# A change to a kernel

A Trainium2 kernel in raw Bass. Each change is traced through the code before it is run; then its result is given, and at the end why.

## The inputs

The reference program's inputs, by name, type and shape:

~~~text
x: float32 [4096, 128]
adj: float32 [4096, 4096]
L0_gnn_kernel: float32 [128, 128]
L0_gnn_bias: float32 [128]
L0_gnn_beta: float32 [4096]
L1_gnn_W: float32 [128, 256]
L1_gnn_b: float32 [128]
L2_gnn_W: float32 [128, 128]
L2_gnn_b: float32 [128]
L2_gnn_gamma: float32 [128]
L2_gnn_beta: float32 [128]
L3_gnn_W_self: float32 [128, 128]
L3_gnn_W_neigh: float32 [128, 128]
~~~

## The kernel

This version passes the check below. Parts that the changes do not touch are left out, as marked.

~~~python
from contextlib import ExitStack
import concourse.bass as bass
from concourse import mybir
NODES, FEATURES, LAYERS = 4096, 128, 4
P = 128
QUADRANTS, QUAD = 4, 32
CHUNK = 512
CHUNKS = NODES // CHUNK
TILE_COLUMNS = 512
TILES = NODES // TILE_COLUMNS
QUAD_COLUMNS = TILE_COLUMNS // QUADRANTS
GROUPS = CHUNK // QUAD
BLOCKS = NODES // P
PAIRS = BLOCKS // 2
TILE_PAIRS = PAIRS // TILES
ROW_BLOCKS = CHUNK // P
QUARTERED = [0, 1, 2, 4, 5, 6]
QUARTERS = len(QUARTERED)
FIRST_RING = 4
SPLIT_RING, NATIVE_RING = 6, 2
RING = SPLIT_RING + NATIVE_RING
PART_RING = 3
SPLIT = [1, 2, 3, 4, 6, 7, 8, 9, 11, 12, 13, 14]
SPLITS = len(SPLIT)
VECTOR_LOW = {3: 5, 12: 14}
GPSIMD_LOW = [n for n in SPLIT if n not in VECTOR_LOW]
NATIVE = [n for n in range(PAIRS) if n not in SPLIT]
DEGREE, CONCAT, BATCHNORM, SAGE = range(4)
OPERANDS_AFTER = {7: (0, 1), 11: (2, 3), 14: (4, 5)}
FIRST_OPERANDS = [(0, 1), (2, 3), (4, 5, 6)]
HIGH_BEFORE, HIGH_AFTER = (1, 2, 3), [(), (4,), (6, 7), (8,), (9, 11), (12,), (13,), (14,)]
TURNED_BEFORE, TURNED_AFTER = (5, 8), [(), (8,), (9,), (10, 11), (12,), (13,), (14,), (15,)]
EPS = 1e-5
SLOPE = 0.2
LOAD = 16 * QUADRANTS
LOOPS = 16 * (1 + ROW_BLOCKS)
CONSTANTS = 16 * 9
def is_number(value):
    return isinstance(value, int)
def slot_of(layer, n):
    if layer == 0:
        return n % FIRST_RING
    if n in SPLIT:
        return SPLIT.index(n) % SPLIT_RING
    return SPLIT_RING + NATIVE.index(n) % NATIVE_RING
def gnn_layers(nc, x, adj, w_degree, bias_degree, self_loop, w_concat, bias_concat, w_batch, bias_batch,
               gamma, shift_batch, w_self, w_neighbour, out):
    f32, f32r = mybir.dt.float32, mybir.dt.float32r
    ACT, ALU, AXIS = mybir.ActivationFunctionType, mybir.AluOpType, mybir.AxisListType
    ds = bass.ds
    adj_tiles = adj.rearrange("(c g r) (t q f) -> c t q r g f", g=GROUPS, r=QUAD, q=QUADRANTS, t=TILES)
    x_by_chunk = x.rearrange("(c q b j) d -> c q j b d", q=QUADRANTS, b=ROW_BLOCKS, j=QUAD)
    loops_by_block = self_loop.rearrange("(c q b j) -> b c q j", q=QUADRANTS, b=ROW_BLOCKS, j=QUAD)
    out_by_chunk = out.rearrange("(c q b j) d -> c q j b d", q=QUADRANTS, b=ROW_BLOCKS, j=QUAD)
    with ExitStack() as ctx:
        def sbuf(name, shape, dtype=f32):
            return ctx.enter_context(nc.sbuf_tensor(name, shape, dtype))
        def psum(name, shape):
            return ctx.enter_context(nc.psum_tensor(name, shape, f32))
        def sem(name):
            return ctx.enter_context(nc.semaphore(name))
        raw = sbuf("raw", [P, TILES, GROUPS, QUAD_COLUMNS])
        turned = sbuf("turned", [P, RING, 2, CHUNK])
        high = sbuf("high", [P, PART_RING, 2, CHUNK], f32r)
        low = sbuf("low", [P, PART_RING, 2, CHUNK], f32r)
        x_rows = sbuf("x_rows", [P, BLOCKS, FEATURES])
        x_blocks = sbuf("x_blocks", [P, BLOCKS, FEATURES])
        x_high = sbuf("x_high", [P, SPLITS, 2, FEATURES], f32r)
        x_low = sbuf("x_low", [P, SPLITS, 2, FEATURES], f32r)
        x_chunk = sbuf("x_chunk", [P, ROW_BLOCKS, FEATURES])
# ... lines 71 to 126 left out
        def half_of(t):
            return halves[QUARTERED.index(t) % 2 if t in QUARTERED else 2]
        def quarter_of(t):
            return quarters[QUARTERED.index(t) % 2]
# ... lines 131 to 138 left out
        pair_turned, pair_used = sem("pair_turned"), sem("pair_used")
# ... lines 140 to 158 left out
        def _(sp):
            def load(layer, c, t):
                k = CHUNKS * layer + c
                if not (is_number(k) and k == 0):
                    if layer == DEGREE or is_number(c) and c == 0 and layer == CONCAT:
                        sp.wait_ge(tile_summed, TILES * (k - 1) + t + 1)
                    else:
                        sp.wait_ge(pair_turned, PAIRS * (k - 1) + TILE_PAIRS * (t + 1))
                for q in (0, 2, 1, 3):
                    lanes = slice(QUAD * q, QUAD * (q + 1))
                    if is_number(c):
                        source = adj_tiles[c, t, q]
                    else:
                        source = adj_tiles[ds(c, 1), t, q].rearrange("a r g f -> (a r) g f")
                    sp.dma_start(raw[lanes, t, :, :], source).then_inc(tile_loaded[t], 16)
            def store(c):
                sp.wait_ge(x_normed, CHUNKS * SAGE + c + 1)
                for q in range(QUADRANTS):
                    if is_number(c):
                        target = out_by_chunk[c, q]
                    else:
                        target = out_by_chunk[ds(c, 1), q].rearrange("a j b d -> (a j) b d")
                    sp.dma_start(target, x_rows[QUAD * q:QUAD * (q + 1), ds(ROW_BLOCKS * c, ROW_BLOCKS), :],
                                 ).then_inc(stored, 16)
# ... lines 183 to 197 left out
            sp.wait_ge(stored, 16 * QUADRANTS * CHUNKS)
        @block.gpsimd
        def _(pool):
            nc.gpsimd.memset(ident[:, :], 0.0).then_inc(bits_made, 1)
            nc.gpsimd.memset(fold[:, :, :], 0.0).then_inc(bits_made, 1)
            pool.wait_ge(bits_made, 2)
            nc.gpsimd.affine_select(out=ident[:, :], in_=ident[:, :], compare_op=ALU.not_equal, fill=1.0,
                                    base=0, pattern=[[-1, P]], channel_multiplier=1).then_inc(identity_made, 1)
            pool.wait_ge(identity_made, 1)
            nc.gpsimd.memset(ones[:, :], 1.0).then_inc(ones_made, 1)
            quadrants = ident[:, :].rearrange("p (q j) -> p q j", q=QUADRANTS)
            for q in range(QUADRANTS):
                nc.gpsimd.tensor_tensor(fold[:, :, :], fold[:, :, :],
                                        quadrants[:, q:q + 1, :].to_broadcast([P, QUADRANTS, QUAD]),
                                        ALU.add).then_inc(identity_made, 1)
                pool.wait_ge(identity_made, q + 2)
            def fold_half(c, t):
                pool.wait_ge(tile_loaded[t], LOAD * (c + 1))
                if t in QUARTERED:
                    i = QUARTERED.index(t)
                    if not (is_number(c) and c == 0 and i < 2):
                        pool.wait_ge(quarter_folded, QUARTERS * c + i - 1)
                elif not (is_number(c) and c == 0 and t < TILES // 2):
                    pool.wait_ge(tile_summed, TILES * c + t - TILES // 2 + 1)
                nc.gpsimd.tensor_tensor(half_of(t), raw[:, t, :, 0:QUAD_COLUMNS // 2],
                                        raw[:, t, :, QUAD_COLUMNS // 2:QUAD_COLUMNS],
                                        ALU.add).then_inc(half_folded, 1)
            def fold_quarter(c, t):
                i = QUARTERED.index(t)
                pool.wait_ge(half_folded, TILES * c + t + 1)
                if i >= 2:
                    pool.wait_ge(tile_summed, TILES * c + QUARTERED[i - 2] + 1)
                elif not (is_number(c) and c == 0):
                    pool.wait_ge(tile_summed, TILES * (c - 1) + QUARTERED[i - 2] + 1)
                nc.gpsimd.tensor_tensor(quarter_of(t), half_of(t)[:, :, 0:QUAD_COLUMNS // 4],
                                        half_of(t)[:, :, QUAD_COLUMNS // 4:QUAD_COLUMNS // 2],
                                        ALU.add).then_inc(quarter_folded, 1)
            def fold_tile(c, t):
                fold_half(c, t)
                if t - 1 in QUARTERED:
                    fold_quarter(c, t - 1)
            def low_part(layer, c, n):
                s = SPLIT.index(n)
                pool.wait_ge(high_ready, SPLITS * (CHUNKS * (layer - 1) + c) + s + 1)
                nc.gpsimd.tensor_tensor(low[:, s % PART_RING], turned[:, slot_of(layer, n)],
                                        high[:, s % PART_RING].bitcast(f32),
                                        ALU.subtract).then_inc(low_ready, 1)
            def low_operand(layer, n):
                s = SPLIT.index(n)
                pool.wait_ge(operand_high, PAIRS * (layer - 1) + n + 1)
                nc.gpsimd.tensor_tensor(x_low[:, s], x_rows[:, 2 * n:2 * n + 2, :], x_high[:, s].bitcast(f32),
                                        ALU.subtract).then_inc(operand_low, 1)
            def add_residual(m):
                pool.wait_ge(leaky_done, m + 1)
                rows = summed[m % 3][:, :, :]
                nc.gpsimd.tensor_tensor(rows, rows, x_rows[:, ROW_BLOCKS * m:ROW_BLOCKS * (m + 1), :],
                                        ALU.add).then_inc(residual_added, 1)
            def low_operands(layer, *chunks):
                for n in SPLIT:
                    if n // TILE_PAIRS in chunks:
                        low_operand(layer, n)
            for t in range(TILES):
                fold_tile(0, t)
            with pool.Fori(1, CHUNKS - 1) as c:
# ... lines 262 to 267 left out
            pool.wait_ge(constants_loaded, CONSTANTS)
            nc.gpsimd.tensor_tensor(w3_self[:, :], w3_self[:, :], ident[:, :], ALU.add).then_inc(self_made, 1)
            for layer in range(1, LAYERS):
                if layer - 1 != BATCHNORM:
                    for n in GPSIMD_LOW:
                        low_part(layer, 0, n)
                        if n == 11:
                            low_operands(layer, CHUNKS - 1)
                else:
                    for n in HIGH_BEFORE:
                        if n in GPSIMD_LOW:
                            low_part(layer, 0, n)
                    add_residual(0)
                    add_residual(1)
                    for m in range(CHUNKS):
                        if m + 2 < CHUNKS:
                            add_residual(m + 2)
                        low_operands(layer, m)
                        for n in HIGH_AFTER[m]:
                            if n in GPSIMD_LOW:
                                low_part(layer, 0, n)
                with pool.Fori(1, CHUNKS - 1) as c:
                    for n in GPSIMD_LOW:
                        low_part(layer, c, n)
                for n in GPSIMD_LOW:
                    low_part(layer, CHUNKS - 1, n)
                    if layer < BATCHNORM and n in OPERANDS_AFTER:
                        low_operands(layer + 1, *OPERANDS_AFTER[n])
                if layer < BATCHNORM:
                    low_operands(layer + 1, CHUNKS - 2)
        @block.scalar
        def _(act):
            def lanes(q):
                return slice(QUAD * q, QUAD * (q + 1))
            act.wait_ge(tile_loaded[1], LOAD)
            for b in range(ROW_BLOCKS):
                act.dma_start(new[CHUNKS * b:CHUNKS * (b + 1), 2, :].rearrange("c (q j) -> c q j", q=QUADRANTS),
                              loops_by_block[b]).then_inc(loops_loaded, 16)
            act.dma_start(w1, w_concat).then_inc(loops_loaded, 16)
            def load_constants():
                loads = [(w0[:, :], w_degree), (w2[:, :], w_batch), (w3_self[:, :], w_self),
                         (w3_neighbour[:, :], w_neighbour),
                         (bias0[:, 0, :], bias_degree.partition_broadcast(P)),
                         (bias1[:, 0, :], bias_concat.partition_broadcast(P))]
                loads += [(to[:, :], a.rearrange("(p a) -> p a", a=1))
                          for to, a in ((bias2, bias_batch), (gamma2, gamma), (beta2, shift_batch))]
                assert CONSTANTS == 16 * len(loads)
                for to, a in loads:
                    act.dma_start(to, a).then_inc(constants_loaded, 16)
            def high_part(layer, c, n):
                s = SPLIT.index(n)
                k = CHUNKS * layer + c
                act.wait_ge(pair_turned, PAIRS * k + n + 1)
                if s >= PART_RING:
                    act.wait_ge(pair_used, PAIRS * k + SPLIT[s - PART_RING] + 1)
                elif not (is_number(k) and k == CHUNKS):
                    act.wait_ge(pair_used, PAIRS * (k - 1) + SPLIT[s - PART_RING] + 1)
                nc.scalar.activation(high[:, s % PART_RING], turned[:, slot_of(layer, n)],
                                     ACT.Copy).then_inc(high_ready, 1)
            def copy_agg(layer, c, parity):
                e = CHUNKS * layer + c
                act.wait_ge(pair_used, PAIRS * (e + 1))
                by_block = agg[:, ds(parity, 1), :].rearrange("p a (q b j) -> p (a b) q j", q=QUADRANTS, b=ROW_BLOCKS)
                if layer == BATCHNORM:
                    to = all_agg_t[:, ds(c, 1), :].rearrange("p a (b q j) -> p (a b) q j", q=QUADRANTS, b=ROW_BLOCKS)
                else:
                    to = agg_t[:, :].rearrange("p (b q j) -> p b q j", q=QUADRANTS, b=ROW_BLOCKS)
                nc.scalar.activation(to, by_block, ACT.Copy).then_inc(agg_copied, 1)
            def stage_chunk(layer, c):
                e = CHUNKS * layer + c
                if layer == DEGREE:
                    if is_number(c) and c == 0:
                        act.wait_ge(identity_made, 1)
                    else:
                        act.wait_ge(loops_added, c)
                else:
                    before = 0 if layer == CONCAT else CHUNKS
                    if is_number(c) and c == 0 and layer == CONCAT:
                        act.wait_ge(loops_added, CHUNKS)
                    else:
                        act.wait_ge(chunk_turned, before + c)
                    act.wait_ge(x_normed, e - CHUNKS + 1)
                nc.scalar.activation(x_chunk[:, :, :], x_rows[:, ds(ROW_BLOCKS * c, ROW_BLOCKS), :],
                                     ACT.Copy).then_inc(chunk_staged, 1)
                if layer == DEGREE:
                    for b in range(ROW_BLOCKS):
                        made = nc.scalar.activation(loops[:, b, :], ident[:, :], ACT.Copy,
                                                    scale=loop_rows[:, ds(ROW_BLOCKS * c + b, 1)])
                    made.then_inc(loops_made, 1)
            def copy_chunk_t(layer, c):
                n = (0 if layer == CONCAT else CHUNKS) + c
                act.wait_ge(chunk_turned, n + 1)
                act.wait_ge(y_done, CHUNKS * layer + c)
                nc.scalar.activation(x_chunk_t[:, :], x_turned[:, :], ACT.Copy).then_inc(chunk_t_copied, 1)
            def copy_degrees(c):
                act.wait_ge(degree_done, c + 1)
                for q in range(QUADRANTS):
                    done = nc.scalar.activation(row_degrees[lanes(q), :],
                                                sums[lanes(q), ROW_BLOCKS * q:ROW_BLOCKS * (q + 1)], ACT.Copy)
                done.then_inc(degree_copied, 1)
            def by_degree(layer, c):
                inverse = inv_looped if layer == DEGREE else inv_degree
                if layer == DEGREE:
                    act.wait_ge(inv_ready, c + 1)
                act.wait_ge(y_done, CHUNKS * layer + c + 1)
                for b in range(ROW_BLOCKS):
                    at = b if layer == DEGREE else ds(ROW_BLOCKS * c + b, 1)
                    scale = inverse[:, b:b + 1] if layer == DEGREE else inverse[:, at]
                    done = nc.scalar.activation(new[:, b, :], y_rows[:, b, :], ACT.Copy, scale=scale)
                done.then_inc(y_scaled, 1)
            def root(layer, c, parity=0):
                act.wait_ge(var_ready, CHUNKS * layer + c + 1)
                nc.scalar.activation(std[:, parity, :], var_eps[:, parity, :], ACT.Sqrt).then_inc(std_ready, 1)
            def normalize(layer, c, rows, parity=0):
                act.wait_ge(norm_ready, CHUNKS * layer + c + 1)
                for b in range(ROW_BLOCKS):
                    to = x_rows[:, ds(ROW_BLOCKS * c + b, 1), :].rearrange("p a d -> p (a d)")
                    done = nc.scalar.activation(to, rows[:, b, :], ACT.Identity, scale=rstd[:, parity, b:b + 1],
                                                bias=minus_mean[:, parity, b:b + 1])
                done.then_inc(x_normed, 1)
            def high_operands(layer, *chunks):
                for m in chunks:
                    act.wait_ge(x_normed, CHUNKS * (layer - 1) + m + 1)
                    act.wait_ge(pair_used, PAIRS * (CHUNKS * layer - 1) + TILE_PAIRS * (m + 1))
                    for n in range(TILE_PAIRS * m, TILE_PAIRS * (m + 1)):
                        to = x_high[:, SPLIT.index(n)] if n in SPLIT else x_blocks[:, 2 * n:2 * n + 2, :]
                        nc.scalar.activation(to, x_rows[:, 2 * n:2 * n + 2, :], ACT.Copy).then_inc(operand_high, 1)
            for m in range(CHUNKS):
# ... lines 396 to 412 left out
                stage_chunk(DEGREE, c)
                copy_degrees(c - 1)
                by_degree(DEGREE, c - 1)
                root(DEGREE, c - 1)
                normalize(DEGREE, c - 1, new)
            copy_agg(DEGREE, CHUNKS - 2, 0)
            stage_chunk(DEGREE, CHUNKS - 1)
            copy_degrees(CHUNKS - 2)
            by_degree(DEGREE, CHUNKS - 2)
            high_operands(CONCAT, *FIRST_OPERANDS[0])
            root(DEGREE, CHUNKS - 2)
            high_operands(CONCAT, *FIRST_OPERANDS[1])
            normalize(DEGREE, CHUNKS - 2, new)
            high_operands(CONCAT, *FIRST_OPERANDS[2])
            def chunk(layer, c, before):
                first = is_number(c) and c == 0
                last = is_number(c) and not first and layer < BATCHNORM
                last_c = CHUNKS - 1 if first else c - 1
                root_at, norm_at = (11, 12) if before == DEGREE else (9, 11)
                for n in SPLIT:
                    high_part(layer, c, n)
                    if n == 2:
                        copy_agg(before, last_c, 1 if first else (c + 1) % 2)
                        if layer in (CONCAT, SAGE):
                            stage_chunk(layer, c)
                    if n == 6 and before == DEGREE:
                        copy_degrees(last_c)
                    if n == 6 and before in (DEGREE, SAGE):
                        by_degree(before, last_c)
                    if n == root_at and before != BATCHNORM:
                        root(before, last_c)
                    if n == norm_at and before != BATCHNORM:
                        normalize(before, last_c, new)
                    if n == norm_at and first:
                        high_operands(layer, CHUNKS - 1)
                    if last and n in OPERANDS_AFTER:
                        high_operands(layer + 1, *OPERANDS_AFTER[n])
                if layer in (CONCAT, SAGE):
                    copy_chunk_t(layer, c)
                if last:
                    high_operands(layer + 1, CHUNKS - 2)
            for layer in (CONCAT, BATCHNORM):
                chunk(layer, 0, layer - 1)
                with act.Fori(1, CHUNKS - 1) as c:
                    chunk(layer, c, layer)
                chunk(layer, CHUNKS - 1, layer)
            high_part(SAGE, 0, HIGH_BEFORE[0])
            copy_agg(BATCHNORM, CHUNKS - 1, 1)
            for n in HIGH_BEFORE[1:]:
                high_part(SAGE, 0, n)
            act.wait_ge(bn_var_ready, 1)
            nc.scalar.activation(bn_std[:, :], bn_var_eps[:, :], ACT.Sqrt).then_inc(bn_std_ready, 1)
            def copy_h(m):
                act.wait_ge(h_done, m + 1)
                nc.scalar.activation(summed[m % 3][:, :, :], h_rows[:, m % 2], ACT.Copy).then_inc(h_copied, 1)
# ... lines 468 to 470 left out
            for m in range(CHUNKS):
# ... lines 472 to 475 left out
                if m + 3 < CHUNKS:
                    copy_h(m + 3)
                for n in HIGH_AFTER[m]:
                    high_part(SAGE, 0, n)
            stage_chunk(SAGE, 0)
            copy_chunk_t(SAGE, 0)
            with act.Fori(1, CHUNKS) as c:
                chunk(SAGE, c, SAGE)
            copy_agg(SAGE, CHUNKS - 1, 1)
            by_degree(SAGE, CHUNKS - 1)
            root(SAGE, CHUNKS - 1)
            normalize(SAGE, CHUNKS - 1, new)
        @block.vector
        def _(dve):
            def turn(layer, c, n):
                k = CHUNKS * layer + c
                t, at = n // TILE_PAIRS, 2 * QUAD * (n % TILE_PAIRS)
                if n % TILE_PAIRS == 0:
                    dve.wait_ge(tile_loaded[t], LOAD * (k + 1))
                if layer == DEGREE:
                    if not (is_number(k) and k == 0 and n < FIRST_RING):
                        dve.wait_ge(pair_used, PAIRS * k + n - FIRST_RING + 1)
                else:
                    ring, kind = (SPLIT_RING, SPLIT) if n in SPLIT else (NATIVE_RING, NATIVE)
                    i = kind.index(n)
                    if i >= ring:
                        dve.wait_ge(pair_used, PAIRS * k + kind[i - ring] + 1)
                    elif is_number(k) and k == CHUNKS:
                        if slot_of(layer, n) < FIRST_RING:
                            dve.wait_ge(pair_used, PAIRS * k - FIRST_RING + slot_of(layer, n) + 1)
                    else:
                        dve.wait_ge(pair_used, PAIRS * (k - 1) + kind[i - ring] + 1)
                nc.vector.transpose(turned[:, slot_of(layer, n)].rearrange("p b (g r) -> p g b r", g=GROUPS),
                                    raw[:, t, :, at:at + 2 * QUAD].rearrange("p g (b j) -> p g b j", b=2),
                                    ).then_inc(pair_turned, 1)
            def low_part(layer, c, n):
                s = SPLIT.index(n)
                dve.wait_ge(high_ready, SPLITS * (CHUNKS * (layer - 1) + c) + s + 1)
                nc.vector.tensor_tensor(low[:, s % PART_RING], turned[:, slot_of(layer, n)],
                                        high[:, s % PART_RING].bitcast(f32),
                                        ALU.subtract).then_inc(vector_low_ready, 1)
            def sum_tile(c, t):
                dve.wait_ge(pair_turned, PAIRS * c + TILE_PAIRS * (t + 1))
                if t in QUARTERED:
                    dve.wait_ge(quarter_folded, QUARTERS * c + QUARTERED.index(t) + 1)
                else:
                    dve.wait_ge(half_folded, TILES * c + t + 1)
                if t == 0 and not is_number(c):
                    dve.wait_ge(rows_summed, c)
                nc.vector.tensor_reduce(row_parts[:, :, t], quarter_of(t) if t in QUARTERED else half_of(t),
                                        AXIS.X, ALU.add).then_inc(tile_summed, 1)
            def sum_rows(c):
                dve.wait_ge(tile_summed, TILES * (c + 1))
                if not is_number(c):
                    dve.wait_ge(degree_done, c)
                nc.vector.tensor_reduce(row_sums[:, :], row_parts[:, :, :], AXIS.X, ALU.add).then_inc(rows_summed, 1)
            statistics_steps, refine_steps = 2, 4
            norm_steps = statistics_steps + refine_steps
# ... lines 534 to 537 left out
            def stepper(base):
                done = [0]
                def step(instruction):
                    done[0] += 1
                    instruction.then_inc(vector_step, 1)
                    dve.wait_ge(vector_step, base + done[0])
                return step, done
            def row_statistics(rows, step, parity=0):
                for b in range(ROW_BLOCKS):
                    last = nc.vector.bn_stats(stats[:, parity, b, :], rows[:, b, :])
                step(last)
            def row_variances(step, parity=0):
                nc.vector.memset(var_eps[:, parity, :], EPS)
                for b in range(ROW_BLOCKS):
                    last = nc.vector.bn_aggr(mean_var[:, parity, b, :], stats[:, parity, b, :])
                step(last)
                nc.vector.tensor_tensor(var_eps[:, parity, :], mean_var[:, parity, :, 1], var_eps[:, parity, :],
                                        ALU.add).then_inc(var_ready, 1)
            def refine(step, r, root_of, square, scratch):
                step(nc.vector.reciprocal(r, root_of))
                step(nc.vector.scalar_tensor_tensor(out=scratch, in0=r, scalar=-0.5, in1=square,
                                                    op0=ALU.mult, op1=ALU.mult))
                step(nc.vector.tensor_tensor(scratch, scratch, r, ALU.mult))
                step(nc.vector.scalar_tensor_tensor(out=r, in0=scratch, scalar=1.5, in1=r,
                                                    op0=ALU.add, op1=ALU.mult))
            def norm_factors(e, step, parity=0):
                dve.wait_ge(std_ready, e + 1)
                refine(step, rstd[:, parity, :], std[:, parity, :], var_eps[:, parity, :], newton[:, parity, :])
                nc.vector.scalar_tensor_tensor(out=minus_mean[:, parity, :], in0=mean_var[:, parity, :, 0],
                                               scalar=-1.0, in1=rstd[:, parity, :], op0=ALU.mult,
                                               op1=ALU.mult).then_inc(norm_ready, 1)
            def epilogue(layer, c):
# ... lines 570 to 572 left out
                def invert():
                    blocks = ds(ROW_BLOCKS * c, ROW_BLOCKS)
                    dve.wait_ge(degree_copied, c + 1)
                    step(nc.vector.tensor_tensor(degree[:, :], row_degrees[:, :], loop_rows[:, blocks], ALU.add))
                    nc.vector.reciprocal(inv_looped[:, :], degree[:, :]).then_inc(inv_ready, 1)
                    dve.wait_ge(inv_ready, c + 1)
                    step(nc.vector.tensor_scalar(degree[:, :], row_degrees[:, :], 1.0, None, ALU.max))
                    step(nc.vector.reciprocal(inv_degree[:, blocks], degree[:, :]))
                def combine():
                    if layer == DEGREE:
# ... lines 583 to 587 left out
                        step(nc.vector.tensor_tensor(new[:, :, :], new[:, :, :], rows, ALU.add))
                    elif layer == CONCAT:
                        dve.wait_ge(y_done, e + 1)
                        nc.vector.tensor_tensor(new[:, :, :], y_rows,
# ... lines 592 to 594 left out
                        step(nc.vector.scalar_tensor_tensor(out=new[:, :, :], in0=new[:, :, :], scalar=0.0,
                                                            in1=rows, op0=ALU.max, op1=ALU.add))
                    elif layer == BATCHNORM:
                        dve.wait_ge(y_done, e + 1)
                        nc.vector.bn_stats(bn_stats[:, ds(c, 1), :].rearrange("p a n -> p (a n)"),
# ... lines 600 to 603 left out
                def statistics():
                    if layer == SAGE:
                        dve.wait_ge(y_read, e + 1)
                    if layer != BATCHNORM:
                        row_statistics(new, step)
                def variances():
                    if layer != BATCHNORM:
                        row_variances(step)
                def factors():
                    if layer != BATCHNORM:
                        norm_factors(e, step)
                        assert done[0] == steps_of[layer], (layer, done[0])
                return (invert if layer == DEGREE else None), combine, statistics, variances, factors
            def chunk(layer, c, before, last_c):
                invert, *parts = epilogue(before, last_c) if before is not None else [None]
                at = (9, 10, 11, 12)
                for n in range(PAIRS):
                    turn(layer, c, n)
                    if before == DEGREE and n in (1, 3):
                        sum_tile(last_c, TILES - 2 + n // TILE_PAIRS)
                        if n == 3:
                            sum_rows(last_c)
                    if n == at[0] - 2 and invert:
                        invert()
                    if n in at and parts:
                        parts[at.index(n)]()
                    for pair, after in VECTOR_LOW.items():
                        if layer != DEGREE and n == after:
                            low_part(layer, c, pair)
                    if layer == DEGREE and n >= 5 and n % TILE_PAIRS == 1:
                        sum_tile(c, n // TILE_PAIRS - 2)
# ... lines 635 to 640 left out
            for layer in (CONCAT, BATCHNORM):
                chunk(layer, 0, layer - 1, CHUNKS - 1)
                with dve.Fori(1, CHUNKS) as c:
                    chunk(layer, c, layer, c - 1)
            for n in range(TURNED_BEFORE[0]):
                turn(SAGE, 0, n)
            _, combine, _, _, _ = epilogue(BATCHNORM, CHUNKS - 1)
# ... lines 648 to 654 left out
            step(nc.vector.tensor_tensor(bn_mean[:, :], bias2[:, :], bn_mean[:, :], ALU.subtract))
            turn(SAGE, 0, TURNED_BEFORE[0])
            dve.wait_ge(bn_std_ready, 1)
            refine(step, bn_rstd[:, :], bn_std[:, :], bn_var_eps[:, :], bn_newton[:, :])
# ... lines 659 to 662 left out
            step(nc.vector.tensor_tensor(bn_shift[:, :], bn_shift[:, :], beta2[:, :], ALU.add))
            nc.vector.tensor_scalar(shift_diag, ident[:, :], bn_shift[:, 0:1], None, ALU.mult,
                                    ).then_inc(shift_ready, 1)
            dve.wait_ge(scale_spread, 1)
            nc.vector.tensor_tensor(w2_scaled, sums[:, 0:FEATURES], w2[:, :], ALU.mult).then_inc(weights_scaled, 1)
            def leaky(m):
                dve.wait_ge(h_copied, m + 1)
                rows = summed[m % 3][:, :, :]
                nc.vector.scalar_tensor_tensor(out=rows, in0=h_rows[:, m % 2], scalar=SLOPE, in1=rows,
                                               op0=ALU.mult, op1=ALU.max).then_inc(leaky_done, 1)
            def chunk_statistics(m):
                dve.wait_ge(residual_added, m + 1)
                row_statistics(summed[m % 3], step, m % 2)
                row_variances(step, m % 2)
            for n in range(TURNED_BEFORE[0] + 1, TURNED_BEFORE[1]):
                turn(SAGE, 0, n)
            leaky(0)
            leaky(1)
            low_part(SAGE, 0, 3)
            chunk_statistics(0)
            for m in range(CHUNKS):
                norm_factors(CHUNKS * BATCHNORM + m, step, m % 2)
                if m + 2 < CHUNKS:
                    leaky(m + 2)
                if m + 1 < CHUNKS:
                    chunk_statistics(m + 1)
                for n in TURNED_AFTER[m]:
                    turn(SAGE, 0, n)
            low_part(SAGE, 0, 12)
            assert first_step[BATCHNORM] + done[0] == first_step[SAGE], done[0]
            with dve.Fori(1, CHUNKS) as c:
                chunk(SAGE, c, SAGE, c - 1)
            for part in epilogue(SAGE, CHUNKS - 1)[1:]:
                part()
        @block.tensor
        def _(pe):
            def multiply(layer, c, n):
                k = CHUNKS * layer + c
                first = is_number(c) and c == 0
                into = agg[:, 0, :] if first else agg[:, ds(c % 2, 1), :].rearrange("p a n -> p (a n)")
                if layer == DEGREE or n not in SPLIT:
                    operands = x_blocks
                    if first and layer == DEGREE:
                        operands = x_rows
                        if n % TILE_PAIRS == 0:
                            pe.wait_ge(rows_loaded[n // TILE_PAIRS], LOAD)
                    elif first and layer > DEGREE:
                        pe.wait_ge(operand_high, PAIRS * (layer - 1) + n + 1)
                    pe.wait_ge(pair_turned, PAIRS * k + n + 1)
                    for b in range(2):
                        last = nc.tensor.matmul(into, operands[:, 2 * n + b, :], turned[:, slot_of(layer, n), b, :],
                                                start=n == 0 and b == 0, stop=n == PAIRS - 1 and b == 1)
                else:
                    s = SPLIT.index(n)
                    if first:
                        pe.wait_ge(operand_low, SPLITS * (layer - 1) + s + 1)
                    pe.wait_ge(high_ready, SPLITS * (k - CHUNKS) + s + 1)
                    for b in range(2):
                        for part in (x_high[:, s], x_low[:, s]):
                            nc.tensor.matmul(into, part[:, b, :], high[:, s % PART_RING, b, :],
                                             start=False, stop=False)
                    if n in GPSIMD_LOW:
                        pe.wait_ge(low_ready, len(GPSIMD_LOW) * (k - CHUNKS) + GPSIMD_LOW.index(n) + 1)
                    else:
                        pe.wait_ge(vector_low_ready, len(VECTOR_LOW) * (k - CHUNKS) + list(VECTOR_LOW).index(n) + 1)
                    for b in range(2):
                        last = nc.tensor.matmul(into, x_high[:, s, b, :], low[:, s % PART_RING, b, :],
                                                start=False, stop=False)
                last.then_inc(pair_used, 1)
            def place_loops():
                pe.wait_ge(loops_loaded, LOOPS)
                pe.wait_ge(identity_made, 1)
                nc.tensor.transpose(sums[:, 0:BLOCKS], loops_raw,
                                    ident[0:BLOCKS, 0:BLOCKS]).then_inc(loops_placed, 1)
            def own_rows(layer, c):
                if layer == DEGREE:
                    into = agg[:, ds(c % 2, 1), :].rearrange("p a (q b j) -> p (a b) q j", q=QUADRANTS, b=ROW_BLOCKS)
                    if is_number(c) and c == 0:
                        pe.wait_ge(identity_made, 1 + QUADRANTS)
                        pe.wait_ge(ones_made, 1)
                        for a in range(2):
                            last = nc.tensor.transpose(x_turned[:, FEATURES * a:FEATURES * (a + 1)],
                                                       w1[:, FEATURES * a:FEATURES * (a + 1)], ident[:, :])
                        last.then_inc(w1_turned, 1)
                    pe.wait_ge(loops_made, c + 1)
                    for b in range(ROW_BLOCKS):
                        last = nc.tensor.matmul(into[:, b], x_chunk[:, b, :],
                                                loops[:, b, :].rearrange("p (q j) -> p q j", q=QUADRANTS),
                                                start=False, stop=False)
                    last.then_inc(loops_added, 1)
                elif layer != BATCHNORM:
                    pe.wait_ge(chunk_staged, CHUNKS * (1 if layer == CONCAT else 2) + c + 1)
                    before = (0 if layer == CONCAT else CHUNKS) + c
                    if not (is_number(before) and before == 0):
                        pe.wait_ge(chunk_t_copied, before)
                    else:
                        pe.wait_ge(w1_copied, 1)
                    for b in range(ROW_BLOCKS):
                        last = nc.tensor.transpose(x_turned[:, P * b:P * (b + 1)], x_chunk[:, b, :], ident[:, :])
                    last.then_inc(chunk_turned, 1)
            def weights(layer, c):
                e = CHUNKS * layer + c
                if layer == DEGREE:
                    pe.wait_ge(rows_summed, c + 1)
                    nc.tensor.matmul(sums[:, 0:GROUPS], fold[:, :, :].rearrange("p u j -> p (u j)"), row_sums[:, :],
                                     start=True, stop=True).then_inc(degree_done, 1)
                pe.wait_ge(agg_copied, e + 1)
                if is_number(e) and e > 0 and c == CHUNKS - 1 and layer == SAGE:
                    pe.wait_ge(y_read, e)
                if layer in (CONCAT, SAGE):
                    pe.wait_ge(chunk_t_copied, (0 if layer == CONCAT else CHUNKS) + c + 1)
                if layer == BATCHNORM:
                    last = nc.tensor.matmul(y[:, :], w2[:, :], all_agg_t[:, ds(c, 1), :].rearrange("p a n -> p (a n)"),
                                            start=True, stop=True)
                for b in range(ROW_BLOCKS if layer != BATCHNORM else 0):
                    cols = slice(P * b, P * (b + 1))
                    if layer == DEGREE:
                        last = nc.tensor.matmul(y[:, cols], agg_t[:, cols], w0[:, :], start=True, stop=True)
                    elif layer == CONCAT:
                        nc.tensor.matmul(y[:, cols], x_chunk_t[:, cols], w1_t[:, 0, :], start=True, stop=False)
                        last = nc.tensor.matmul(y[:, cols], agg_t[:, cols], w1_t[:, 1, :], start=False, stop=True)
                    else:
                        nc.tensor.matmul(y_self[:, cols], x_chunk_t[:, cols], w3_self[:, :], start=True, stop=True)
                        last = nc.tensor.matmul(y[:, cols], agg_t[:, cols], w3_neighbour[:, :], start=True, stop=True)
                last.then_inc(y_done, 1)
            def chunk(layer, c, before, last_c):
                for n in range(PAIRS):
                    multiply(layer, c, n)
                    if is_number(c) and c == 0 and layer == DEGREE and n == 7:
                        place_loops()
                    if before is not None and n == (3 if before == DEGREE else 1):
                        weights(before, last_c)
                    if n == 12:
                        own_rows(layer, c)
            def batch_normed(m):
                if m >= 2:
                    pe.wait_ge(leaky_done, m - 1)
                for b in range(ROW_BLOCKS):
                    cols = slice(P * b, P * (b + 1))
                    nc.tensor.matmul(h[:, m % 2, cols], ones[:, :], shift_diag, start=True, stop=False)
                    last = nc.tensor.matmul(h[:, m % 2, cols], all_agg_t[:, m, cols], w2_scaled,
                                            start=False, stop=True)
                last.then_inc(h_done, 1)
            for layer in (DEGREE, CONCAT, BATCHNORM):
                chunk(layer, 0, layer - 1 if layer else None, CHUNKS - 1)
# ... lines 808 to 829 left out
_INS = ["x", "adj", "L0_gnn_kernel", "L0_gnn_bias", "L0_gnn_beta", "L1_gnn_W", "L1_gnn_b", "L2_gnn_W", "L2_gnn_b",
        "L2_gnn_gamma", "L2_gnn_beta", "L3_gnn_W_self", "L3_gnn_W_neigh"]
def kernel(**inputs):
# ... lines 833 to 837 left out
    for name in _INS:
        a = np.ascontiguousarray(inputs[name])
        arrays[f"in_{name}"] = a
        args.append(nc.dram_tensor(f"in_{name}", a.shape, mybir.dt.from_np(a.dtype), kind="ExternalInput").ap())
    args.append(nc.dram_tensor("out", (NODES, FEATURES), mybir.dt.float32, kind="ExternalOutput").ap())
# ... lines 843 to 845 left out
~~~

## The check

Each version is built for the chip and then run in the instruction-level simulator with its race detector on. The run must end, and the outputs must be finite and agree with the reference within bounds. A version can fail by a data race, a semaphore race, a deadlock, NaN or inf, wrong values, a read of memory that it has not written, or a refusal by the build. The simulator fills memory that was never written with NaN and refuses most reads of bytes that still belong to an earlier tile.

## Change 1, to the kernel above

~~~diff
--- before.py
+++ after.py
@@ -17,19 +17,21 @@
 QUARTERED = [0, 1, 2, 4, 5, 6]
 QUARTERS = len(QUARTERED)
 FIRST_RING = 4
-SPLIT_RING, NATIVE_RING = 6, 2
+SPLIT_RING, NATIVE_RING = 5, 3
 RING = SPLIT_RING + NATIVE_RING
-PART_RING = 3
-SPLIT = [1, 2, 3, 4, 6, 7, 8, 9, 11, 12, 13, 14]
+SPLIT = [1, 2, 4, 5, 7, 8, 10, 11, 13, 14, 15]
 SPLITS = len(SPLIT)
-VECTOR_LOW = {3: 5, 12: 14}
+SPLIT_SLOTS = [0, 1, 2, 3, 4, 0, 1, 2, 3, 4, 2]
+NATIVE_SLOTS = [0, 1, 2, 0, 1]
+PART_RING, PART_SLOTS = 3, [0, 1, 2, 0, 1, 2, 0, 1, 2, 0, 1]
+VECTOR_LOW = {14: 15}
 GPSIMD_LOW = [n for n in SPLIT if n not in VECTOR_LOW]
 NATIVE = [n for n in range(PAIRS) if n not in SPLIT]
 DEGREE, CONCAT, BATCHNORM, SAGE = range(4)
-OPERANDS_AFTER = {7: (0, 1), 11: (2, 3), 14: (4, 5)}
+OPERANDS_AFTER = {7: (0, 1), 11: (2, 3), 13: (4, 5)}
 FIRST_OPERANDS = [(0, 1), (2, 3), (4, 5, 6)]
-HIGH_BEFORE, HIGH_AFTER = (1, 2, 3), [(), (4,), (6, 7), (8,), (9, 11), (12,), (13,), (14,)]
-TURNED_BEFORE, TURNED_AFTER = (5, 8), [(), (8,), (9,), (10, 11), (12,), (13,), (14,), (15,)]
+HIGH_BEFORE, HIGH_AFTER = (1, 2, 4), [(), (5,), (7,), (8, 10), (11,), (13,), (14,), (15,)]
+TURNED_BEFORE, TURNED_AFTER = (6, 8), [(), (8,), (9,), (10,), (11, 12), (13,), (14,), (15,)]
 EPS = 1e-5
 SLOPE = 0.2
 LOAD = 16 * QUADRANTS
@@ -37,12 +39,17 @@
 CONSTANTS = 16 * 9
 def is_number(value):
     return isinstance(value, int)
+def held_before(slots, i):
+    earlier = [j for j in range(i) if slots[j] == slots[i]]
+    if earlier:
+        return earlier[-1], 0
+    return max(j for j in range(len(slots)) if slots[j] == slots[i]), 1
 def slot_of(layer, n):
     if layer == 0:
         return n % FIRST_RING
     if n in SPLIT:
-        return SPLIT.index(n) % SPLIT_RING
-    return SPLIT_RING + NATIVE.index(n) % NATIVE_RING
+        return SPLIT_SLOTS[SPLIT.index(n)]
+    return SPLIT_RING + NATIVE_SLOTS[NATIVE.index(n)]
 def gnn_layers(nc, x, adj, w_degree, bias_degree, self_loop, w_concat, bias_concat, w_batch, bias_batch,
                gamma, shift_batch, w_self, w_neighbour, out):
     f32, f32r = mybir.dt.float32, mybir.dt.float32r
@@ -239,8 +246,8 @@
             def low_part(layer, c, n):
                 s = SPLIT.index(n)
                 pool.wait_ge(high_ready, SPLITS * (CHUNKS * (layer - 1) + c) + s + 1)
-                nc.gpsimd.tensor_tensor(low[:, s % PART_RING], turned[:, slot_of(layer, n)],
-                                        high[:, s % PART_RING].bitcast(f32),
+                nc.gpsimd.tensor_tensor(low[:, PART_SLOTS[s]], turned[:, slot_of(layer, n)],
+                                        high[:, PART_SLOTS[s]].bitcast(f32),
                                         ALU.subtract).then_inc(low_ready, 1)
             def low_operand(layer, n):
                 s = SPLIT.index(n)
@@ -318,11 +325,10 @@
                 s = SPLIT.index(n)
                 k = CHUNKS * layer + c
                 act.wait_ge(pair_turned, PAIRS * k + n + 1)
-                if s >= PART_RING:
-                    act.wait_ge(pair_used, PAIRS * k + SPLIT[s - PART_RING] + 1)
-                elif not (is_number(k) and k == CHUNKS):
-                    act.wait_ge(pair_used, PAIRS * (k - 1) + SPLIT[s - PART_RING] + 1)
-                nc.scalar.activation(high[:, s % PART_RING], turned[:, slot_of(layer, n)],
+                before, ago = held_before(PART_SLOTS, s)
+                if not (ago and is_number(k) and k == CHUNKS):
+                    act.wait_ge(pair_used, PAIRS * (k - ago) + SPLIT[before] + 1)
+                nc.scalar.activation(high[:, PART_SLOTS[s]], turned[:, slot_of(layer, n)],
                                      ACT.Copy).then_inc(high_ready, 1)
             def copy_agg(layer, c, parity):
                 e = CHUNKS * layer + c
@@ -428,16 +434,16 @@
                 first = is_number(c) and c == 0
                 last = is_number(c) and not first and layer < BATCHNORM
                 last_c = CHUNKS - 1 if first else c - 1
-                root_at, norm_at = (11, 12) if before == DEGREE else (9, 11)
+                root_at, norm_at = (10, 11) if before == DEGREE else (8, 10)
                 for n in SPLIT:
                     high_part(layer, c, n)
                     if n == 2:
                         copy_agg(before, last_c, 1 if first else (c + 1) % 2)
                         if layer in (CONCAT, SAGE):
                             stage_chunk(layer, c)
-                    if n == 6 and before == DEGREE:
+                    if n == 5 and before == DEGREE:
                         copy_degrees(last_c)
-                    if n == 6 and before in (DEGREE, SAGE):
+                    if n == 5 and before in (DEGREE, SAGE):
                         by_degree(before, last_c)
                     if n == root_at and before != BATCHNORM:
                         root(before, last_c)
@@ -496,23 +502,21 @@
                     if not (is_number(k) and k == 0 and n < FIRST_RING):
                         dve.wait_ge(pair_used, PAIRS * k + n - FIRST_RING + 1)
                 else:
-                    ring, kind = (SPLIT_RING, SPLIT) if n in SPLIT else (NATIVE_RING, NATIVE)
-                    i = kind.index(n)
-                    if i >= ring:
-                        dve.wait_ge(pair_used, PAIRS * k + kind[i - ring] + 1)
-                    elif is_number(k) and k == CHUNKS:
+                    slots, kind = (SPLIT_SLOTS, SPLIT) if n in SPLIT else (NATIVE_SLOTS, NATIVE)
+                    before, ago = held_before(slots, kind.index(n))
+                    if ago and is_number(k) and k == CHUNKS:
                         if slot_of(layer, n) < FIRST_RING:
                             dve.wait_ge(pair_used, PAIRS * k - FIRST_RING + slot_of(layer, n) + 1)
                     else:
-                        dve.wait_ge(pair_used, PAIRS * (k - 1) + kind[i - ring] + 1)
+                        dve.wait_ge(pair_used, PAIRS * (k - ago) + kind[before] + 1)
                 nc.vector.transpose(turned[:, slot_of(layer, n)].rearrange("p b (g r) -> p g b r", g=GROUPS),
                                     raw[:, t, :, at:at + 2 * QUAD].rearrange("p g (b j) -> p g b j", b=2),
                                     ).then_inc(pair_turned, 1)
             def low_part(layer, c, n):
                 s = SPLIT.index(n)
                 dve.wait_ge(high_ready, SPLITS * (CHUNKS * (layer - 1) + c) + s + 1)
-                nc.vector.tensor_tensor(low[:, s % PART_RING], turned[:, slot_of(layer, n)],
-                                        high[:, s % PART_RING].bitcast(f32),
+                nc.vector.tensor_tensor(low[:, PART_SLOTS[s]], turned[:, slot_of(layer, n)],
+                                        high[:, PART_SLOTS[s]].bitcast(f32),
                                         ALU.subtract).then_inc(vector_low_ready, 1)
             def sum_tile(c, t):
                 dve.wait_ge(pair_turned, PAIRS * c + TILE_PAIRS * (t + 1))
@@ -678,7 +682,6 @@
                 turn(SAGE, 0, n)
             leaky(0)
             leaky(1)
-            low_part(SAGE, 0, 3)
             chunk_statistics(0)
             for m in range(CHUNKS):
                 norm_factors(CHUNKS * BATCHNORM + m, step, m % 2)
@@ -688,7 +691,8 @@
                     chunk_statistics(m + 1)
                 for n in TURNED_AFTER[m]:
                     turn(SAGE, 0, n)
-            low_part(SAGE, 0, 12)
+            for n in VECTOR_LOW:
+                low_part(SAGE, 0, n)
             assert first_step[BATCHNORM] + done[0] == first_step[SAGE], done[0]
             with dve.Fori(1, CHUNKS) as c:
                 chunk(SAGE, c, SAGE, c - 1)
@@ -719,15 +723,15 @@
                     pe.wait_ge(high_ready, SPLITS * (k - CHUNKS) + s + 1)
                     for b in range(2):
                         for part in (x_high[:, s], x_low[:, s]):
-                            nc.tensor.matmul(into, part[:, b, :], high[:, s % PART_RING, b, :],
+                            nc.tensor.matmul(into, part[:, b, :], high[:, PART_SLOTS[s], b, :],
                                              start=False, stop=False)
                     if n in GPSIMD_LOW:
                         pe.wait_ge(low_ready, len(GPSIMD_LOW) * (k - CHUNKS) + GPSIMD_LOW.index(n) + 1)
                     else:
                         pe.wait_ge(vector_low_ready, len(VECTOR_LOW) * (k - CHUNKS) + list(VECTOR_LOW).index(n) + 1)
                     for b in range(2):
-                        last = nc.tensor.matmul(into, x_high[:, s, b, :], low[:, s % PART_RING, b, :],
-                                                start=False, stop=False)
+                        last = nc.tensor.matmul(into, x_high[:, s, b, :], low[:, PART_SLOTS[s], b, :],
+                                                start=False, stop=n == PAIRS - 1 and b == 1)
                 last.then_inc(pair_used, 1)
             def place_loops():
                 pe.wait_ge(loops_loaded, LOOPS)
~~~

### Trace

1. The hunks in order.
 - Constants: `SPLIT_RING, NATIVE_RING` becomes 5, 3, so `RING` stays 8. `SPLIT` has 11 pairs, with slot tables for `turned` and for `high`/`low`. `VECTOR_LOW` is `{14: 15}`. The `OPERANDS_AFTER`, `HIGH_*` and `TURNED_*` schedules change.
 - `held_before` is new, and `slot_of` uses the tables.
 - GpSimd `low_part`: slot index of `low`, `high`.
 - `high_part`: slot, and its `pair_used` wait.
 - ACT `chunk`: `root_at`, `norm_at`, and the position of `copy_degrees` and `by_degree`.
 - `turn`: its `pair_used` wait. DVE `low_part`: slot.
 - SAGE prologue on DVE: `low_part(SAGE, 0, 3)` goes, and the tail loops over `VECTOR_LOW`.
 - PE `multiply`: slots, and `stop` on the split branch.

2. Tables. `NATIVE` is [0, 3, 6, 9, 12], five entries against five `NATIVE_SLOTS`; `SPLIT_SLOTS` and `PART_SLOTS` have eleven each. Turned slots by pair are 1:0, 2:1, 4:2, 5:3, 7:4, 8:0, 10:1, 11:2, 13:3, 14:4, 15:2, and native 0:5, 3:6, 6:7, 9:5, 12:6. All lie in 0..7. `x_high` and `x_low` shrink from 12 to 11 entries, and `SPLIT.index` reaches 10 at most.

3. Is a turned slot freed before it is rewritten? For 8, 10, 11, 13, 14, 15 `held_before` gives pairs 1, 2, 4, 5, 7, 11 of the same chunk; for 9 and 12 it gives 0 and 3. For 1, 2, 4, 5, 7 it gives 8, 10, 15, 13, 14 of the previous chunk, and for 0, 3, 6 it gives 9, 12, 6. Each is the last holder. `last.then_inc(pair_used, 1)` follows matmuls that waited on the low part, which waited on the high part, so one count covers ACT, GpSimd, DVE and PE readers.

4. The first CONCAT chunk, k = 8. DEGREE used slot n % 4, so slots 0..3 last held pairs 12..15. The wait `PAIRS * k - FIRST_RING + slot_of(layer, n) + 1` for slot 2 (pair 4) is 128 - 4 + 3 = 127, which is pair 14 used. That matches. Slots 4..7 are not written by DEGREE turns and get no wait. The order of their first use changes: slot 5 now at n = 0, slot 6 at n = 3, formerly slot 6 at n = 0 and slot 7 at n = 5. That would matter only if `halves` or `quarters` shared these bytes while `sum_tile` reads them after n = 1 and 3. Their definitions lie in left-out lines, and no printed line shows such sharing.

5. High and low rings. `PART_SLOTS` is s % 3 for s = 0..10, but 11 is no multiple of 3, hence the table. Holder of s = 0 is s = 9 (pair 14) of the previous chunk, of s = 1 is s = 10 (pair 15), of s = 2 is s = 8 (pair 13). `high_part` waits for exactly those with `ago` 1. The old index `SPLIT[s - PART_RING]` would have named the wrong ones, and it is gone. `low` uses the same slot and each writer first waits on `high_ready`, so DVE's write of `low` slot 0 for pair 14 is ordered before GpSimd's for pair 1 through PE and ACT.

6. Counters. `GPSIMD_LOW` is [1, 2, 4, 5, 7, 8, 10, 11, 13, 15], ten increments a chunk. `VECTOR_LOW` gives one, after turn 15. PE waits 10·(k-8)+index+1 and (k-8)+1. In SAGE chunk 0, GpSimd runs `HIGH_BEFORE` 1, 2, 4, then 5; 7; 8, 10; 11; 13; 15, while 14 is filtered out and done by DVE after its loop: again ten and one, in order. `high_ready` rises by 11 in that same order.

7. Steady chunk: can the engines block each other? DVE turn 15 waits for pair 11, whose low part is on GpSimd, so DVE's pending low part for 14 is not needed by it. ACT waits at `root` after high 8 for `var_ready`, raised after turn 11; turns 9, 10, 11 need pairs 0, 2, 4; the high parts of 2 and 4 precede the root, and pair 0 is native. `normalize` after high 10 needs factors after turn 12, which needs pair 3. With `before == DEGREE`, `copy_degrees` after high 5 needs `degree_done`, from PE after pair 3, and `invert` after turn 7 then finds it; `combine` at n = 9 follows. No circle forms.

8. The operand handover. On a last chunk ACT after 7, 11, 13 refreshes chunks (0,1), (2,3), (4,5), waiting for pairs 3, 7, 11, all at or below what ACT has already issued. GpSimd has 7, 11, 13 in `GPSIMD_LOW`, so `low_operands` fires at the same points; chunk 6 follows on both. Chunk 7 comes in the next layer's first chunk: ACT after `norm_at` (11 or 10), GpSimd at `n == 11`. `low_operand` runs in `SPLIT` order, so PE's `operand_low` count per s holds. Pair 15, now split, is covered by chunk 7.

9. SAGE chunk 0 on DVE. Turns: 0..5, 6, 7, then 8; 9; 10; 11, 12; 13; 14; 15: all sixteen in order. The waits at m = 1..7 are pairs 1, 0, 2, (4, 3), 5, 7, 11, whose operand chunks are 0, 0, 1, 2, 2, 3, 5. Each comes from an earlier m. ACT's high parts wait: 5 on 1, 7 on 2, 8 on 4, 10 on 5, 11 on 7, 13 on 8, 14 on 10, 15 on 11. At m = 3, pair 5 needs operands of chunk 2 and low 5, placed at GpSimd m = 1. At m = 6, pair 10 needs chunk 5 and low 10 from m = 3.

10. Does `own_rows` at PE n = 12 trap the loop? It waits for `stage_chunk(SAGE, 0)`, which follows ACT's loop. The largest wait inside either loop is pair 11, used before n = 12, so the loop ends. `batch_normed(7)` needs `leaky(5)`, which precedes DVE's turn at m = 3 and needs only ACT's `copy_h(5)` at m = 2. PE's interleaving is left out.

11. PSUM group. `start` is still on pair 0, which stays native. Pair 15 now ends on the low product with `stop=n == PAIRS - 1 and b == 1`; the Trainium skill says in its PSUM page that `last_mm` has no observable effect on hardware, so the value is untouched. The lower products remain in fp32 accumulation. Pairs 3, 6, 9, 12 move to native, and 5, 10, 15 move to the existing split form, so magnitudes of error stay alike.

12. Weighing. No printed line gives a wrong slot, count or circle. The riskiest new access is turn 15 into turned slot 2, held by pair 11 in the same chunk, closed by `dve.wait_ge(pair_used, PAIRS * (k - ago) + kind[before] + 1)` with `ago` 0. The remaining doubt is the unseen buffer layout of step 4. The forecast is a pass.

Verdict before the run: it passes the check (chance of passing: 83 in 100).

### Result

The version passed the check.

## Why change 1 passed

A near version deadlocked:

~~~text
DeadlockException: Deadlock detected!
simulate(): machine quiescent with 8 timeline(s) still parked — deadlock:
  Core 0: PE waits for PL, PL waits for ACT, ACT waits for PE.
  The program has branches, so an instruction said to be still to come may never run.
  Core 0: PE is stuck at I-4527 (EventSemaphore, just before kernel.py:726): operand_low (Sem152) is 19 and must be >= 20. PL I-1655 (TensorTensor, kernel.py:255) would add 1, but comes 37 instructions after I-1583, where PL is stuck; 10 more instructions would add to it.
[cut]
~~~

From that version to this one:

~~~diff
--- before.py
+++ after.py
@@ -29,5 +29,5 @@
 NATIVE = [n for n in range(PAIRS) if n not in SPLIT]
 DEGREE, CONCAT, BATCHNORM, SAGE = range(4)
-OPERANDS_AFTER = {7: (0, 1), 11: (2, 3), 14: (4, 5)}
+OPERANDS_AFTER = {7: (0, 1), 11: (2, 3), 13: (4, 5)}
 FIRST_OPERANDS = [(0, 1), (2, 3), (4, 5, 6)]
 HIGH_BEFORE, HIGH_AFTER = (1, 2, 4), [(), (5,), (7,), (8, 10), (11,), (13,), (14,), (15,)]
~~~

The change could most easily have broken where operands pass to the next layer. GpSimd tests `n in OPERANDS_AFTER` inside `for n in GPSIMD_LOW`, while ACT loops over `SPLIT`. With `VECTOR_LOW = {14: 15}`, pair 14 leaves `GPSIMD_LOW`, so a key 14 would still fire on ACT and never on GpSimd. The line that keeps it right is `OPERANDS_AFTER = {7: (0, 1), 11: (2, 3), 13: (4, 5)}`, the only line in which the near version differs.

There `low_operands` for chunks 4 and 5 (split pairs 8, 10, 11) was never issued. The message fits the count: layer CONCAT gives 11; for BATCHNORM, chunks 0 to 3 give 5, chunk 6 gives 1 and chunk 7 gives 2, in all 19. PE needs 11 + 8 + 1 = 20 at pair 13. The next increments are the 11 for SAGE, matching one instruction plus "10 more", and they lie behind Pool's own wait. Pool waits for ACT and ACT for PE, so the circle closes. Waits 17 to 19 were met by increments for other pairs, so PE likely used old `x_low` entries for 8, 10 and 11 first.

In the earlier kernel key 14 was safe, because `VECTOR_LOW` held 3 and 12. The rule comes from the code: every key must be visited by both loops.

On a chip. No chip run of this version is shown, and a pass in the simulator leaves that open.

The trace in hindsight. The forecast was right. Step 8 decided it: "GpSimd has 7, 11, 13 in `GPSIMD_LOW`" is the exact condition that the near version breaks with key 14. Step 12 ranked another access, turn 15 into slot 2, as riskiest; the near run points to the operand handover instead.

Step 4 rested on the left-out layout of `halves` and `quarters`, step 10 on the left-out PE interleaving of the batch products, and the closing remark of step 11 about error size was a guess. The pass settles these for the simulator check: no sharing or circle was reported, and the values were within bounds.

To carry over. When a pair moves from one engine's work list to another's, check that every schedule keyed on pair numbers still uses keys that each loop testing it visits, and recount the semaphore the skipped call would have raised.
